# Self-attention block followed by top-2 routed gated experts

A Trainium2 kernel in raw Bass, and a series of changes to it. Each change is traced through the code, then its result is given.

The kernel takes 8 images as 4 pairs: PE, ScalarE and VectorE compute self-attention per pair, and GpSimd scatters the normalised token rows into per-expert regions of `xs`. The rows are then taken in 39 slots of 128 rows, grouped into 10 quads; SP loads each quad's rows and expert weights, PE runs six `up` steps and one `down`, ScalarE applies Silu and VectorE multiplies. A slot's expert and row number are computed in three phases, as pairs become known, and SP reads them from `table`. PSUM banks are reused between the stages, `weights` has 12 slots and `x_in` has 4. All order between engines, and between dependent VectorE instructions, comes from explicit semaphore counts.

## The inputs

The reference program's inputs, by name, type and shape:

~~~text
x: float32 [8, 64, 16, 16]
L0_conv_w_kq: float32 [32, 64]
L0_conv_b_kq: float32 [32]
L0_conv_w_v: float32 [32, 64]
L0_conv_b_v: float32 [32]
L0_conv_w_o: float32 [64, 32]
L0_conv_b_o: float32 [64]
L0_ffn_router_w: float32 [8, 64]
L0_ffn_w1: float32 [8, 682, 64]
L0_ffn_w2: float32 [8, 64, 682]
L0_ffn_w3: float32 [8, 682, 64]
~~~

## The kernel

This version passes the check below. Parts that the changes do not touch are left out, as marked.

~~~python
from contextlib import ExitStack
import concourse.bass as bass
from concourse import mybir
F32 = mybir.dt.float32
BF16 = mybir.dt.bfloat16
I32 = mybir.dt.int32
U32 = mybir.dt.uint32
ALU = mybir.AluOpType
ACT = mybir.ActivationFunctionType
AX = mybir.AxisListType
B, C, N = 8, 64, 256
CK = 32
E, H = 8, 682
K_TOP = 2
P = 128
TILES = B * N // P
BLK = 512
TPB = N // P
QUARTERS = 4
EPS = (1e-6, 1e-5)
PAIRS = B // 2
TPP = 2 * TPB
TX = E + C
UW = E + TX
UX = UW + 1
SUB = P
QUAD = 4
CAP = B * N
NS = E + (K_TOP * CAP - 1) // SUB
NQ = -(-NS // QUAD)
MOST = CAP // SUB
KNOWN = (2, 3, PAIRS)
PHASES = len(KNOWN)
OPENED = (0, 8, 16, NS)
assert all(OPENED[p + 1] <= -(-(K_TOP * 2 * N * KNOWN[p] - E * (SUB - 1)) // SUB) for p in range(PHASES - 1))
RW = C + 1
ID = C
FULL = H // P
TAIL = H - FULL * P
TAIL_AT = FULL * P
TAIL_W = C + TAIL
HP = TAIL_AT + TAIL_W
CHUNKS = FULL + 1
WW = HP + CHUNKS * C
STEPS = CHUNKS
PARK = K_TOP * CAP
YROWS = PARK + NS * SUB
WQUADS = 3
WSLOTS = WQUADS * QUAD
XRING = 4
RING = 4
ZW = E * CAP * RW // (QUARTERS * P * 8)
def metaformer(nc, x_tok, projections, value_output, experts, xs, ys, out):
    with ExitStack() as ctx:
        def sb(name, shape, dt=F32):
            return ctx.enter_context(nc.sbuf_tensor(name, shape, dt))
        def sem(name):
            return ctx.enter_context(nc.semaphore(name))
        psum = ctx.enter_context(nc.psum_tensor("psum", [P, 8, BLK], F32))
# ... lines 60 to 187 left out
        S_BANK, T_BANK, K_BANK, U_BANK = psum[:, 0:4, 0:N], bank[4][:, 0:N], bank[4][:, N:2 * N], bank[5][:, 0:4 * UW]
        RANK_BANK, PT_BANK = bank[5][:, 4 * UW:4 * UW + (TPP + 1) * E], bank[6]
        O_BANK = (bank[7], bank[5][:, 4 * UW + (TPP + 1) * E:])
        H1_BANK, H3_BANK, Y_BANK, X_BANK, R_BANK = bank[0:2], (bank[3], bank[4], bank[2]), bank[5], bank[6], bank[7]
        TAIL_BANKS = psum[:, 1:3, 0:2 * SUB]
        TABLES = 9 + PHASES
        CONST_DMAS = 2
        def members(i):
            return range(min(QUAD, NS - QUAD * i))
# ... lines 197 to 204 left out
        def pair(p):
            return slice(TPP * p, TPP * (p + 1))
# ... lines 207 to 214 left out
        def all_scattered(engine):
            for r in range(RING):
                engine.wait_ge(y_scattered[r], 16 * sum(len(members(i)) for i in range(r, NQ, RING)))
        def load_results(engine, q):
            by_token = ys[0:PARK, :].rearrange("(p t k) c -> p t k c", t=TILES, k=K_TOP)
            engine.dma_start(y_in[:, quarter(q), :, :], by_token[:, quarter(q), :, :]).then_inc(y_loaded[q], 16)
        def store(engine, q, h):
# ... lines 222 to 226 left out
        def _(sp):
            early = (slice(0, TPP), slice(TPP, TILES))
            sp.dma_start(x_sb[:, early[0], :], x_tok[:, early[0], :]).then_inc(x_loaded[0], 16)
            sp.dma_start(vo[:], value_output).then_inc(consts_loaded, 16)
            sp.dma_start(proj[:], projections).then_inc(consts_loaded, 16)
            sp.dma_start(x_sb[:, early[1], :], x_tok[:, early[1], :]).then_inc(x_loaded[1], 16)
            sp.wait_ge(zeros_made, 1)
            for q in range(QUARTERS):
                part = xs[E * CAP // QUARTERS * q:E * CAP // QUARTERS * (q + 1), :]
                sp.dma_start(part.rearrange("(p r) c -> p (r c)", p=P).rearrange("p (r z) -> p r z", z=ZW),
                             zeros[:].unsqueeze(1).to_broadcast([P, 8, ZW])).then_inc(xs_cleared, 16)
            def load_weights(i, owners):
                if i >= WQUADS:
                    sp.wait_ge(hid_used, i - WQUADS + 1)
                for h in members(i):
                    slot = (QUAD * i + h) % WSLOTS
                    sp.dma_start(weights[:, slot, :], experts[bass.ds(owners[h], 1)].rearrange("o p c -> p (o c)")
                                 ).then_inc(w_loaded[slot], 16)
            def owners_of(i):
                return [sp.value_load(table[0:1, 0, QUAD * i + h:QUAD * i + h + 1], min_val=0, max_val=E - 1)
                        for h in members(i)]
            def rows_of(i):
                return [sp.value_load(table[0:1, 1, QUAD * i + h:QUAD * i + h + 1], min_val=0, max_val=E * CAP - SUB)
                        for h in members(i)]
            def load_rows(i, at):
                if i >= XRING:
                    sp.wait_ge(y_row_ready, i - XRING + 1)
                    sp.wait_ge(x_paired, i - XRING + 1)
                for h in members(i):
                    sp.dma_start(x_in[:, i % XRING, h, :], xs[bass.ds(at[h], SUB), :]).then_inc(x_in_loaded[i % XRING], 16)
            def landed(p):
                sp.wait_ge(dispatched[p], 16 * TPP * K_TOP * (KNOWN[p] - (KNOWN[p - 1] if p else 0)))
            sp.wait_ge(table_ready, 1)
            load_weights(0, owners_of(0))
            early_rows, second_owners = [rows_of(0), rows_of(1)], owners_of(1)
# ... lines 262 to 265 left out
            for p in range(1, PHASES):
                sp.wait_ge(table_ready, p + 1)
                for i in quads_of(p):
                    at = rows_of(i)
                    if i == quads_of(p)[0]:
                        landed(p)
# ... lines 272 to 276 left out
            for q in range(QUARTERS):
                store(sp, q, 0)
            sp.wait_ge(stored, 16 * 2 * QUARTERS)
        @block.gpsimd
        def _(pool):
# ... lines 282 to 291 left out
            def add_biases(p):
# ... lines 293 to 295 left out
                nc.gpsimd.tensor_tensor(x_base[:, pair(p), E:], x_sb[:, pair(p), :],
                                        bias_x[:, E:].unsqueeze(1).to_broadcast([P, TPP, C]), ALU.add).then_inc(x_based, 1)
            def t_deviation(p):
                pool.wait_ge(moments_t_ready, p + 1)
                nc.gpsimd.tensor_scalar(variance_t[:, pair(p)], moments_t[:, pair(p), 1], EPS[1], None,
                                        ALU.add).then_inc(variance_t_ready, 1)
                pool.wait_ge(variance_t_ready, p + 1)
                nc.gpsimd.tensor_tensor(rstd_t[:, pair(p)], variance_t[:, pair(p)], neg_half[:, pair(p)],
                                        ALU.pow).then_inc(rstd_t_ready, 1)
            def scatter_row(p, at):
                if at % K_TOP == 0:
                    pool.wait_ge(tn_ready, TPP * p + at // K_TOP + 1)
                if at == 0:
                    pool.wait_ge(pos_ready, p + 1)
                    if p == 0:
                        pool.wait_ge(xs_cleared, 16 * QUARTERS)
                nc.gpsimd.indirect_dma_start(
                    xs, bass.IndirectOffsetOnAxis(ap=pos[:, p, at:at + 1], axis=0),
                    xrows[:, TPP * p + at // K_TOP, at % K_TOP, :], None).then_inc(dispatched[phase_of(p)], 16)
            def scatter_result(j):
                i, h = divmod(j, QUAD)
# ... lines 317 to 338 left out
            nc.gpsimd.affine_select(out=before[:], in_=ones[:], compare_op=ALU.is_gt, fill=0.0, base=0,
                                    pattern=[[1, P]], channel_multiplier=-1).then_inc(tables_made, 1)
            count_up(xrows[:].bitcast(I32)[:, :, :, ID], [[K_TOP, TILES], [1, K_TOP]], 0, TILES * K_TOP)
            count_up(base[:], [[CAP, E]], 0, 0)
            count_up(steps_sub[:], [[SUB, MOST]], SUB, 0)
            for p in range(PHASES):
                count_up(slot_at[:, OPENED[p]:OPENED[p + 1]], [[SUB, OPENED[p + 1] - OPENED[p]]], 0, 0)
            count_up(slot_no[:], [[1, 1]], 0, 1)
            count_up(y_row[:], [[SUB, NS]], PARK, 1)
            nc.gpsimd.affine_select(out=upto[:], in_=upto[:], compare_op=ALU.is_ge, fill=0.0, base=0,
                                    pattern=[[1, E], [-1, E]], channel_multiplier=0).then_inc(tables_made, 1)
            add_biases(0)
            add_biases(1)
            inverse_deviation(3)
            add_biases(2)
            add_biases(3)
            pool.wait_ge(tables_made, TABLES)
            t_deviation(0)
            for p in range(PAIRS):
                for at in range(TPP * K_TOP):
                    if p == 0 and at == TPP * K_TOP - 2 or p == 2 and at == TPP:
                        t_deviation(p + 1)
                    scatter_row(p, at)
                if p == 1:
                    t_deviation(2)
            for j in range(NS):
                scatter_result(j)
        @block.scalar
        def _(act):
            def normalise(p):
                act.wait_ge(scale_ready, 2 * (p + 1))
                for m in range(2):
                    for i in range(TPB):
                        t = TPP * p + TPB * m + i
                        ins = nc.scalar.activation(xn[:, p, i, m, :], x_sb[:, t, :], ACT.Identity,
                                                   bias=shift_x[:, t:t + 1], scale=rstd[:, t:t + 1])
                ins.then_inc(xn_ready, 1)
            def xT_copy(p):
                act.wait_ge(xT_done, p + 1)
                if p >= 2:
                    act.wait_ge(u_done, p - 1)
                nc.scalar.copy(xT[:, p % 2, :], T_BANK).then_inc(xT_ready, 1)
            def kq_copy(p):
                act.wait_ge(kq_done, p + 1)
                if p >= 2:
                    act.wait_ge(sim_done, p - 1)
                nc.scalar.activation(kq[:, p % 2, :], K_BANK, ACT.Identity, bias=bk).then_inc(kq_ready, 1)
            def u_copy(p):
                act.wait_ge(u_done, p + 1)
                nc.scalar.copy(u_sb[:, pair(p), 0:UW].rearrange("p (m i) c -> p i m c", i=TPB),
                               U_BANK.rearrange("p (i m c) -> p i m c", i=TPB, c=UW)).then_inc(u_ready, 1)
            def exponentials(b):
                act.wait_ge(max_ready, b + 1)
                if b >= 2:
                    act.wait_ge(probsT_done, b - 1)
                for i in range(2):
                    ins = nc.scalar.activation(probs[:, b % 2, i, :], S_BANK[:, 2 * (b % 2) + i, :], ACT.Exp,
                                               bias=neg_max[:, b, i:i + 1])
                ins.then_inc(probs_ready, 1)
            def probsT_copy(b):
                act.wait_ge(probsT_done, b + 1)
                if b >= 2:
                    act.wait_ge(attn_done, b - 1)
                nc.scalar.copy(probsT[:, b % 2, :, :], PT_BANK[:].rearrange("p (j n) -> p j n", n=N)
                               ).then_inc(probsT_ready, 1)
            nc.scalar.preload_act_table(ACT.Exp)
            act.wait_ge(consts_loaded, 16 * CONST_DMAS)
            normalise(0)
            xT_copy(0)
            kq_copy(0)
            normalise(1)
            exponentials(0)
            xT_copy(1)
            exponentials(1)
            u_copy(0)
            probsT_copy(0)
            kq_copy(1)
            probsT_copy(1)
            normalise(2)
            xT_copy(2)
            kq_copy(2)
            exponentials(2)
            exponentials(3)
            normalise(3)
            for p in range(1, PAIRS):
                probsT_copy(2 * p)
                probsT_copy(2 * p + 1)
                u_copy(p)
                if p + 2 < PAIRS:
                    xT_copy(p + 2)
                    kq_copy(p + 2)
                if p + 1 < PAIRS:
                    exponentials(2 * p + 2)
                    exponentials(2 * p + 3)
                if p + 2 == PAIRS:
                    nc.scalar.preload_act_table(ACT.Silu)
            def columns(i):
                act.wait_ge(x_turned, i + 1)
                if i >= 2:
                    act.wait_ge(h3_done, STEPS * (i - 1))
                nc.scalar.copy(live(i, x_cols[:, i % 2, :]), live(i, X_BANK)).then_inc(x_cols_ready, 1)
            def silu(g):
                i, s = divmod(g, STEPS)
                act.wait_ge(h1_done, g + 1)
                if g >= 3:
                    act.wait_ge(hid_done, g - 2)
                if s < FULL:
                    nc.scalar.activation(live(i, act_sb[:, g % 3, :]), live(i, H1_BANK[g % 2]), ACT.Silu
                                         ).then_inc(silu_done, 1)
                else:
                    act.wait_ge(h3_done, g + 1)
                    nc.scalar.activation(act_sb[0:TAIL, g % 3, :].rearrange("p (k n) -> p k n", k=2),
                                         TAIL_BANKS[C:C + TAIL], ACT.Silu).then_inc(silu_done, 1)
            def y_copy(i):
                act.wait_ge(hid_used, i + 1)
                if i >= 2:
                    act.wait_ge(y_turned, i - 1)
                n = len(members(i))
                whole, odd = P * (n // 2), C * (n % 2)
                ins = nc.scalar.copy(y_cols[:, i % 2, 0:whole], Y_BANK[:, 0:whole])
                if odd:
                    ins = nc.scalar.copy(y_cols[0:odd, i % 2, whole:whole + P], Y_BANK[0:odd, whole:whole + P])
                ins.then_inc(y_copied, 1)
            columns(0)
            for i in range(NQ):
                if i >= 1:
                    y_copy(i - 1)
                for s in range(STEPS):
                    silu(STEPS * i + s)
                    if s == (3 if i == 0 else 0) and i + 1 < NQ:
                        columns(i + 1)
            y_copy(NQ - 1)
            nc.scalar.preload_act_table(ACT.Exp)
            act.wait_ge(shifted, 1)
            nc.scalar.activation(expo[:], shift[:], ACT.Exp).then_inc(exponents, 1)
            all_scattered(act)
            for q in range(1, QUARTERS, 2):
                load_results(act, q)
            for q in range(QUARTERS):
                if q >= 2:
                    store(act, q - 2, 1)
                act.wait_ge(result_turned, q + 1)
                nc.scalar.copy(result[:, images(q), :], bank[q][:, 0:N].rearrange("p (b n) -> p b n", n=P)
                               ).then_inc(result_ready, 1)
            store(act, QUARTERS - 2, 1)
            store(act, QUARTERS - 1, 1)
        @block.vector
        def _(dve):
            steps = [0]
            def chain(ins):
                steps[0] += 1
                ins.then_inc(dve_step, 1)
                dve.wait_ge(dve_step, steps[0])
            def x_statistics(p):
                for t in range(TPP * p, TPP * (p + 1)):
                    ins = nc.vector.bn_stats(parts[:, 0, t, :], x_sb[:, t, :])
                chain(ins)
# ... lines 496 to 504 left out
            def x_logits(p):
# ... lines 506 to 510 left out
                nc.vector.tensor_tensor(x_base[:, pair(p), 0:E], x_base[:, pair(p), 0:E],
                                        bias_x[:, 0:E].unsqueeze(1).to_broadcast(dims), ALU.add).then_inc(logits_ready, 1)
            def row_max(b):
                dve.wait_ge(sim_done, b // 2 + 1)
                at = 2 * (b % 2)
                nc.vector.tensor_reduce(neg_max[:, b, :], S_BANK[:, at:at + 2, :], AX.X, ALU.max, negate=True
                                        ).then_inc(max_ready, 1)
            def residual(b):
                o = O_BANK[b % 2][:, 0:2 * (TX + 1)].rearrange("p (i c) -> p i c", c=TX + 1)
                dve.wait_ge(attn_done, b + 1)
                nc.vector.reciprocal(inv_sum[:, b, :], o[:, :, TX]).then_inc(sum_inverted, 1)
                dve.wait_ge(logits_ready, b // 2 + 1)
                dve.wait_ge(x_based, b // 2 + 1)
                dve.wait_ge(sum_inverted, b + 1)
                for i in range(TPB):
                    ins = nc.vector.scalar_tensor_tensor(out=rows[:, TPB * b + i, 0:TX], in0=o[:, i, 0:TX],
                                                         scalar=inv_sum[:, b, i:i + 1], in1=x_base[:, TPB * b + i, :],
                                                         op0=ALU.mult, op1=ALU.add)
                ins.then_inc(t_ready, 1)
            def tops(b):
                dve.wait_ge(t_ready, b + 1)
                for t in range(TPB * b, TPB * (b + 1)):
                    ins = nc.vector.max(out=sorted8[:, t, :], in_=rows[:, t, 0:E])
                chain(ins)
                for t in range(TPB * b, TPB * (b + 1)):
                    ins = nc.vector.max_index(out=index8[:, t, :], in_max=sorted8[:, t, :], in_values=rows[:, t, 0:E])
                chain(ins)
            def choose(p):
                if p == 0:
                    dve.wait_ge(tables_made, TABLES)
                dims = [P, TPP, K_TOP, E]
                nc.vector.tensor_tensor(chosen[:, pair(p), :, :],
                                        order[:].unsqueeze(1).unsqueeze(1).to_broadcast(dims),
                                        index8[:, pair(p), 0:K_TOP].unsqueeze(3).to_broadcast(dims),
                                        ALU.is_equal).then_inc(chosen_ready, 1)
                dve.wait_ge(chosen_ready, p + 1)
                nc.vector.tensor_tensor(taken[:, pair(p), :], chosen[:, pair(p), 0, :], chosen[:, pair(p), 1, :],
                                        ALU.add).then_inc(taken_ready, 1)
            def t_statistics(p):
                dve.wait_ge(t_ready, 2 * (p + 1))
                for t in range(TPP * p, TPP * (p + 1)):
                    ins = nc.vector.bn_stats(parts[:, 1, t, :], rows[:, t, E:TX])
                chain(ins)
                for t in range(TPP * p, TPP * (p + 1)):
                    ins = nc.vector.bn_aggr(moments_t[:, t, :], parts[:, 1, t, :])
                ins.then_inc(moments_t_ready, 1)
            def normalise_t(p):
                dve.wait_ge(rstd_t_ready, p + 1)
                for t in range(TPP * p, TPP * (p + 1)):
                    ins = nc.vector.tensor_scalar(xrows[:, t, :, 0:C], rows[:, t:t + 1, E:TX].to_broadcast([P, K_TOP, C]),
                                                  moments_t[:, t, 0:1], rstd_t[:, t:t + 1], ALU.subtract, ALU.mult)
                    ins.then_inc(tn_ready, 1)
            def carry_on(p):
                dve.wait_ge(taken_ready, p + 1)
                if p >= 1:
                    dve.wait_ge(carry_ready, p)
                with nc.allow_low_precision(reason="counts: whole and below 2^8"):
                    chain(nc.vector.tensor_reduce(in_pair[:], taken[:, pair(p), :].rearrange("p t e -> p e t"), AX.X, ALU.add))
                nc.vector.tensor_tensor(carry[:, p + 1, :], carry[:, p, :], in_pair[:], ALU.add).then_inc(carry_ready, 1)
            def positions(p):
                dve.wait_ge(rank_done, p + 1)
                rank = RANK_BANK[:, 0:TPP * E].rearrange("p (t e) -> p t e", e=E)
                nc.vector.tensor_tensor(place[:, p % 2, :, :, :], chosen[:, pair(p), :, :],
                                        rank.unsqueeze(2).to_broadcast([P, TPP, K_TOP, E]), ALU.mult).then_inc(rank_read, 1)
                dve.wait_ge(rank_read, p + 1)
                with nc.allow_low_precision(reason="row numbers: whole and below 2^24"):
                    nc.vector.tensor_reduce(pos[:, p, :].rearrange("p (t c) -> p t c", c=K_TOP), place[:, p % 2, :, :, :],
                                            AX.X, ALU.add).then_inc(pos_ready, 1)
                for k in range(PHASES):
                    if KNOWN[k] == p + 1:
                        nc.vector.tensor_tensor(taken_by[:, k, :], RANK_BANK[:, TPP * E:(TPP + 1) * E], base[:],
                                                ALU.subtract).then_inc(counts_ready, 1)
            def subtiles_of_experts(p):
                dve.wait_ge(counts_ready, p + 1)
                last = p == PHASES - 1
                dims = [P, E, MOST]
                chain(nc.vector.scalar_tensor_tensor(out=over[:], in0=taken_by[:, p, :].unsqueeze(2).to_broadcast(dims),
                                                     scalar=float(SUB - 1) if last else 0.0,
                                                     in1=steps_sub[:].unsqueeze(1).to_broadcast(dims),
                                                     op0=ALU.add, op1=ALU.is_ge))
                chain(nc.vector.tensor_reduce(full[:], over[:], AX.X, ALU.add))
                if p > 0:
                    chain(nc.vector.tensor_tensor(full[:], full[:], used[:, p - 1, :], ALU.subtract))
                chain(nc.vector.tensor_tensor(upto_full[:], upto[:], full[:].unsqueeze(1).to_broadcast([P, E, E]),
                                              ALU.mult))
                chain(nc.vector.tensor_reduce(ends[:], upto_full[:], AX.X, ALU.add))
            def owners_of_slots(p):
                own = slice(OPENED[p], OPENED[p + 1])
                n = OPENED[p + 1] - OPENED[p]
                chain(nc.vector.tensor_scalar(given[:], ends[:], float(SUB), None, ALU.mult))
                end = given[:, 0:E - 1].unsqueeze(1).to_broadcast([P, n, E - 1])
                chain(nc.vector.tensor_tensor(passed[:, own, :], slot_at[:, own].unsqueeze(2).to_broadcast([P, n, E - 1]),
                                              end, ALU.is_ge))
                chain(nc.vector.tensor_reduce(owner[:, own], passed[:, own, :], AX.X, ALU.add))
                nc.vector.tensor_copy(table[:, 0, own], owner[:, own]).then_inc(dve_step, 1)
                steps[0] += 1
                chain(nc.vector.tensor_tensor(starts[:, own, :], passed[:, own, :], end, ALU.mult))
                chain(nc.vector.tensor_reduce(first[:, own], starts[:, own, :], AX.X, ALU.max))
                chain(nc.vector.tensor_tensor(row_at[:, own], slot_at[:, own], first[:, own], ALU.subtract))
            def rows_of_slots(p):
                own = slice(OPENED[p], OPENED[p + 1])
                n = OPENED[p + 1] - OPENED[p]
                all_e = [P, n, E]
                if p == 0:
                    nc.vector.scalar_tensor_tensor(out=table[:, 1, own], in0=owner[:, own], scalar=float(CAP),
                                                   in1=row_at[:, own], op0=ALU.mult, op1=ALU.add).then_inc(table_ready, 1)
                    return
                chain(nc.vector.scalar_tensor_tensor(out=begin[:], in0=used[:, p - 1, :], scalar=float(SUB), in1=base[:],
                                                     op0=ALU.mult, op1=ALU.add))
                chain(nc.vector.tensor_tensor(of_owner[:, own, :], order[:].unsqueeze(1).to_broadcast(all_e),
                                              owner[:, own].unsqueeze(2).to_broadcast(all_e), ALU.is_equal))
                chain(nc.vector.tensor_tensor(starts_e[:, own, :], of_owner[:, own, :],
                                              begin[:].unsqueeze(1).to_broadcast(all_e), ALU.mult))
                chain(nc.vector.tensor_reduce(owned[:, own], starts_e[:, own, :], AX.X, ALU.add))
                chain(nc.vector.tensor_tensor(owned[:, own], owned[:, own], row_at[:, own], ALU.add))
                nc.vector.tensor_scalar(table[:, 1, own], owned[:, own], float(E * CAP - SUB), None, ALU.min
                                        ).then_inc(table_ready, 1)
            def used_up(p):
                chain(nc.vector.tensor_scalar(given[:], ends[:], float(OPENED[p + 1] - OPENED[p]), None, ALU.min))
                before_ = slice(0, E - 1)
                if p == 0:
                    chain(nc.vector.tensor_copy(used[:, p, :], given[:]))
                else:
                    chain(nc.vector.tensor_tensor(used[:, p, :], used[:, p - 1, :], given[:], ALU.add))
                chain(nc.vector.tensor_tensor(used[:, p, 1:], used[:, p, 1:], given[:, before_], ALU.subtract))
# ... lines 636 to 685 left out
            row_max(0)
            row_max(1)
            x_statistics(3)
            dve.wait_ge(biases_ready, 1)
            x_logits(0)
            scales(3)
            def pair_up(i):
                slot, n = i % XRING, len(members(i))
                dve.wait_ge(x_in_loaded[slot], landed_in(i))
                if i >= 2:
                    dve.wait_ge(x_turned, i - 1)
                nc.vector.tensor_copy(x_pairs[:, i % 2, 0:n, :, :], x_in[:, slot, 0:n, 0:C].unsqueeze(2)
                                      .to_broadcast([P, n, 2, C])).then_inc(x_paired, 1)
                own = slice(QUAD * i, QUAD * i + n)
                ids = x_in[:, slot, 0:n, ID].bitcast(I32)
                if own.stop <= OPENED[PHASES - 1]:
                    nc.vector.tensor_copy(y_row[:, own], ids).then_inc(y_row_ready, 1)
                else:
                    dve.wait_ge(keep_ready, 1)
                    nc.vector.copy_predicated(y_row[:, own], keep[:, own], ids).then_inc(y_row_ready, 1)
            for p in range(PAIRS):
                if p == KNOWN[0]:
                    subtiles_of_experts(0)
                    owners_of_slots(0)
                    rows_of_slots(0)
                if p >= 1:
                    x_logits(p)
                if 1 <= p < PAIRS - 1:
                    row_max(2 * p + 2)
                    row_max(2 * p + 3)
                residual(2 * p)
                tops(2 * p)
                residual(2 * p + 1)
                t_statistics(p)
                tops(2 * p + 1)
                choose(p)
                carry_on(p)
                if p == PAIRS - 1:
                    used_up(0)
                    subtiles_of_experts(1)
                positions(p)
                normalise_t(p)
                if p == 0:
                    row_max(2)
                    row_max(3)
            pair_up(0)
            def multiply(g):
                i, s = divmod(g, STEPS)
                dve.wait_ge(silu_done, g + 1)
                dve.wait_ge(h3_done, g + 1)
                if i >= 2:
                    dve.wait_ge(hid_used, i - 1)
                if s < FULL:
                    nc.vector.tensor_tensor(live(i, hid[:, i % 2, s, :]), live(i, H3_BANK[g % 3]),
                                            live(i, act_sb[:, g % 3, :]), ALU.mult).then_inc(hid_done, 1)
                else:
                    nc.vector.tensor_tensor(hid[0:TAIL, i % 2, s, :].rearrange("p (k n) -> p k n", k=2), TAIL_BANKS[0:TAIL],
                                            act_sb[0:TAIL, g % 3, :].rearrange("p (k n) -> p k n", k=2),
                                            ALU.mult).then_inc(hid_done, 1)
            def results(i):
                dve.wait_ge(y_turned, i + 1)
                if i >= RING:
                    dve.wait_ge(y_scattered[i % RING], 16 * sum(len(members(k)) for k in range(i % RING, i, RING)))
                n = len(members(i))
                nc.vector.tensor_copy(y_out[:, i % RING, 0:n, :], R_BANK[:, 0:C * n].rearrange("p (h c) -> p h c", c=C)
                                      ).then_inc(y_out_ready, 1)
            def tables_between(i, s):
                if (i, s) == (0, 1):
                    owners_of_slots(1)
                elif (i, s) == (0, 2):
                    pair_up(1)
                    rows_of_slots(1)
                elif (i, s) == (0, 5):
                    used_up(1)
                    subtiles_of_experts(2)
                elif (i, s) == (1, 1):
                    owners_of_slots(2)
                elif (i, s) == (1, 3):
                    rows_of_slots(2)
                elif (i, s) == (1, 5):
                    occupancy(2)
                elif (i, s) == (3, 4):
                    gate_shifts()
            for i in range(NQ):
                for s in range(STEPS):
                    multiply(STEPS * i + s)
                    if s == 0 and i >= 1:
                        results(i - 1)
                    tables_between(i, s)
                if i + 2 < NQ:
                    pair_up(i + 2)
            results(NQ - 1)
            weigh()
            dve.wait_ge(gates_ready, 1)
            for q in range(QUARTERS):
                dve.wait_ge(y_loaded[q], 16)
                nc.vector.tensor_tensor(weighted[:, quarter(q), :, :], y_in[:, quarter(q), :, :],
                                        gates[:, quarter(q), :].unsqueeze(3).to_broadcast([P, TILES // QUARTERS, K_TOP, C]),
                                        ALU.mult).then_inc(y_weighted, 1)
                dve.wait_ge(y_weighted, q + 1)
# ... lines 786 to 788 left out
        def _(pe):
            def transpose_x(p):
                pe.wait_ge(xn_ready, p + 1)
                if p >= 1:
                    pe.wait_ge(kq_ready, p)
                for i in range(TPB):
                    ins = nc.tensor.transpose(T_BANK[:, P * i:P * (i + 1)], xn[:, p, i, :, :], ident[:])
                ins.then_inc(xT_done, 1)
            def key_query(p):
                pe.wait_ge(xT_ready, p + 1)
                nc.tensor.matmul(K_BANK, wk, xT[:, p % 2, :], start=True, stop=True).then_inc(kq_done, 1)
            def value_out(p):
                if p >= 1:
                    pe.wait_ge(u_ready, p)
                    pe.wait_ge(t_ready, 2 * p)
                    pe.wait_ge(rank_read, p)
                    pe.wait_ge(counts_ready, sum(k <= p for k in KNOWN))
                for i in range(TPB):
                    ins = nc.tensor.matmul(U_BANK[:, 2 * UW * i:2 * UW * (i + 1)], xT[:, p % 2, P * i:P * (i + 1)], wu_x[:],
                                           start=True, stop=True)
                ins.then_inc(u_done, 1)
            def similarity(p):
                pe.wait_ge(kq_ready, p + 1)
                if p >= 1:
                    pe.wait_ge(probs_ready, 2 * p)
                for g in range(4):
                    part, i = slice(CK * g, CK * (g + 1)), g % 2
                    ins = nc.tensor.matmul(S_BANK[:, g, :], kq[part, p % 2, P * i:P * (i + 1)], kq[part, p % 2, :],
                                           start=True, stop=True)
                ins.then_inc(sim_done, 1)
            def transpose_probs(b):
                pe.wait_ge(probs_ready, b + 1)
                if b >= 1:
                    pe.wait_ge(probsT_ready, b)
                for i in range(2):
                    for j in range(2):
                        ins = nc.tensor.transpose(PT_BANK[:, N * j + P * i:N * j + P * (i + 1)],
                                                  probs[:, b % 2, i, P * j:P * (j + 1)], ident[:])
                ins.then_inc(probsT_done, 1)
            def attend(b):
                pe.wait_ge(probsT_ready, b + 1)
                pe.wait_ge(u_ready, b // 2 + 1)
                if b >= 2:
                    pe.wait_ge(t_ready, b - 1)
                for i in range(2):
                    for j in range(2):
                        ins = nc.tensor.matmul(O_BANK[b % 2][:, (TX + 1) * i:(TX + 1) * (i + 1)],
                                               probsT[:, b % 2, j, P * i:P * (i + 1)], u_sb[:, 2 * b + j, E:],
                                               start=(j == 0), stop=(j == 1))
                ins.then_inc(attn_done, 1)
            def rank(p):
                if p == 0:
                    pe.wait_ge(tables_made, TABLES)
                else:
                    pe.wait_ge(carry_ready, p)
                    pe.wait_ge(rank_read, p)
                    pe.wait_ge(counts_ready, sum(k <= p for k in KNOWN))
                pe.wait_ge(u_ready, p + 1)
                pe.wait_ge(t_ready, 2 * (p + 1))
                pe.wait_ge(taken_ready, p + 1)
                first_, ranks = TPP * p, RANK_BANK[:, 0:TPP * E]
                nc.tensor.matmul(ranks, before[:], taken[:, pair(p), :], start=True, stop=False)
                for t in range(TPP - 1):
                    nc.tensor.matmul(ranks[:, E * (t + 1):], ones[:], taken[:, first_ + t:first_ + t + 1, :]
                                     .to_broadcast([P, TPP - 1 - t, E]), start=False, stop=False)
                if p + 1 in KNOWN:
                    sums = RANK_BANK[:, TPP * E:(TPP + 1) * E]
                    for t in range(first_, first_ + TPP):
                        nc.tensor.matmul(sums, ones[:], taken[:, t, :], start=False, stop=False)
                    nc.tensor.matmul(sums, ones[:], carry[:, p, :], start=False, stop=False)
                nc.tensor.matmul(ranks, ones[:], carry[:, p:p + 1, :].to_broadcast([P, TPP, E]),
                                 start=False, stop=True).then_inc(rank_done, 1)
# ... lines 861 to 871 left out
            nc.tensor.matmul(bank[6][:, 2 * UW:2 * UW + E], wuT[:, P:2 * P], wr[:], start=True, stop=True
                             ).then_inc(bias_logits_done, 1)
            key_query(0)
            similarity(0)
            transpose_x(1)
            pe.wait_ge(wu_ready, 2)
            value_out(0)
            pe.wait_ge(biases_ready, 1)
            transpose_probs(0)
            key_query(1)
            transpose_probs(1)
            attend(0)
            attend(1)
            similarity(1)
            transpose_x(2)
            key_query(2)
            rank(0)
            for p in range(1, PAIRS):
                transpose_probs(2 * p)
                if p >= 2:
                    rank(p - 1)
                transpose_probs(2 * p + 1)
                value_out(p)
                if p + 2 < PAIRS:
                    transpose_x(p + 2)
                if p + 1 < PAIRS:
                    similarity(p + 1)
                if p + 2 < PAIRS:
                    key_query(p + 2)
                attend(2 * p)
                attend(2 * p + 1)
            rank(PAIRS - 1)
            def turn_x(i):
                pe.wait_ge(x_paired, i + 1)
                if i == 0:
                    pe.wait_ge(probsT_ready, B)
                else:
                    pe.wait_ge(x_cols_ready, i)
                for h in members(i):
                    ins = nc.tensor.transpose(X_BANK[:, P * h:P * (h + 1)], x_pairs[:, i % 2, h, :, :], ident[:])
                ins.then_inc(x_turned, 1)
            def up(g):
                i, s = divmod(g, STEPS)
                if s == 0:
                    pe.wait_ge(x_cols_ready, i + 1)
                    for h in members(i):
# ... lines 918 to 923 left out
                for h in members(i):
# ... lines 925 to 931 left out
                    else:
# ... lines 933 to 938 left out
                        else:
                            second_ = ins
                first_.then_inc(h1_done, 1)
                second_.then_inc(h3_done, 1)
            def down(i):
                if i >= 1:
                    pe.wait_ge(y_copied, i)
                else:
                    pe.wait_ge(hid_cleared, 1)
                    pe.wait_ge(rank_read, PAIRS)
                    pe.wait_ge(counts_ready, PHASES)
                for s in range(STEPS):
                    pe.wait_ge(hid_done, STEPS * i + s + 1)
                    for h in members(i):
                        slot = (QUAD * i + h) % WSLOTS
                        at = SUB * h if s < FULL else tail_at(h)
                        ins = nc.tensor.matmul(Y_BANK[C * (h % 2):C * (h % 2 + 1), P * (h // 2):P * (h // 2 + 1)],
                                               weights[:, slot, HP + C * s:HP + C * (s + 1)], hid[:, i % 2, s, at:at + SUB],
                                               start=(s == 0 and h < 2), stop=(s == STEPS - 1), skip_group_check=True)
                ins.then_inc(hid_used, 1)
            def turn_y(i):
                pe.wait_ge(y_copied, i + 1)
                if i >= 1:
                    pe.wait_ge(y_out_ready, i)
                else:
                    pe.wait_ge(t_ready, B)
                n = len(members(i))
                for k in range(-(-n // 2)):
                    m = C * min(2, n - 2 * k)
                    ins = nc.tensor.transpose(R_BANK[:, P * k:P * k + m], y_cols[0:m, i % 2, P * k:P * (k + 1)], ident[0:m, 0:m])
                ins.then_inc(y_turned, 1)
            pe.wait_ge(probs_ready, B)
            pe.wait_ge(t_ready, B)
            turn_x(0)
            for i in range(NQ):
                for s in range(STEPS):
                    up(STEPS * i + s)
                    if s == (2 if i == 0 else 0) and i + 1 < NQ:
                        turn_x(i + 1)
                    if s == 0 and i >= 1:
                        turn_y(i - 1)
                down(i)
            turn_y(NQ - 1)
            pe.wait_ge(hid_done, STEPS * NQ)
            for b in range(B):
                at = P * (b % 2)
                for h in range(TPB):
                    nc.tensor.matmul(bank[b // 2][C * h:C * (h + 1), at:at + P], rows[:, TPB * b + h, E:TX], ident[:],
                                     start=(b % 2 == 0), stop=False)
            for q in range(QUARTERS):
                pe.wait_ge(summed, q + 1)
                for b in range(2 * q, 2 * (q + 1)):
                    at = P * (b % 2)
                    ins = nc.tensor.matmul(bank[q][:, at:at + P], total_y[:, tiles(b), :], ident[:],
                                           start=False, stop=(b % 2 == 1))
                ins.then_inc(result_turned, 1)
def kernel(**inputs):
# ... lines 996 to 1018 left out
    arrays = {
        "x_tok": a["x"].reshape(B, C, N // P, P).transpose(3, 0, 2, 1).reshape(P, TILES, C),
        "projections": np.concatenate([wk, wr, np.tile(a["L0_conv_b_kq"], 4)[:, None]], axis=1),
# ... lines 1022 to 1026 left out
    args = [nc.dram_tensor(k, v.shape, F32, kind="ExternalInput").ap() for k, v in arrays.items()]
    out = nc.dram_tensor("out", (B, C, N), F32, kind="ExternalOutput").ap()
    xs = nc.dram_tensor("xs", (E * CAP, RW), F32).ap()
    ys = nc.dram_tensor("ys", (YROWS, C), F32).ap()
# ... lines 1031 to 1034 left out
~~~

## The check

Each version is built for the chip and then run in the instruction-level simulator with its race detector on. The run must end, and the outputs must be finite and agree with the reference within bounds. A version can fail by a data race (a PSUM bank conflict among them), a semaphore race, a deadlock, NaN or inf, wrong values, a read of memory that it has not written, or a refusal by the build. The simulator fills memory that was never written with NaN and refuses most reads of bytes that still belong to an earlier tile.

## Change 1, to the kernel above

~~~diff
--- before.py
+++ after.py
@@ -239,6 +239,8 @@
                 if i >= WQUADS:
                     sp.wait_ge(hid_used, i - WQUADS + 1)
                 for h in members(i):
+                    if i >= WQUADS and h > 0:
+                        sp.wait_ge(h1_done, STEPS * (i - WQUADS + 1) + h)
                     slot = (QUAD * i + h) % WSLOTS
                     sp.dma_start(weights[:, slot, :], experts[bass.ds(owners[h], 1)].rearrange("o p c -> p (o c)")
                                  ).then_inc(w_loaded[slot], 16)
@@ -356,7 +358,7 @@
             t_deviation(0)
             for p in range(PAIRS):
                 for at in range(TPP * K_TOP):
-                    if p == 0 and at == TPP * K_TOP - 2 or p == 2 and at == TPP:
+                    if p == 0 and at == TPP * K_TOP - 2 or p == 2 and at == K_TOP:
                         t_deviation(p + 1)
                     scatter_row(p, at)
                 if p == 1:
@@ -417,21 +419,18 @@
             normalise(2)
             xT_copy(2)
             kq_copy(2)
-            exponentials(2)
-            exponentials(3)
             normalise(3)
             for p in range(1, PAIRS):
+                exponentials(2 * p)
                 probsT_copy(2 * p)
-                probsT_copy(2 * p + 1)
                 u_copy(p)
                 if p + 2 < PAIRS:
                     xT_copy(p + 2)
+                exponentials(2 * p + 1)
+                probsT_copy(2 * p + 1)
+                if p + 2 < PAIRS:
                     kq_copy(p + 2)
-                if p + 1 < PAIRS:
-                    exponentials(2 * p + 2)
-                    exponentials(2 * p + 3)
-                if p + 2 == PAIRS:
-                    nc.scalar.preload_act_table(ACT.Silu)
+            nc.scalar.preload_act_table(ACT.Silu)
             def columns(i):
                 act.wait_ge(x_turned, i + 1)
                 if i >= 2:
@@ -465,7 +464,7 @@
                     y_copy(i - 1)
                 for s in range(STEPS):
                     silu(STEPS * i + s)
-                    if s == (3 if i == 0 else 0) and i + 1 < NQ:
+                    if s == (1 if i == 0 else 0) and i + 1 < NQ:
                         columns(i + 1)
             y_copy(NQ - 1)
             nc.scalar.preload_act_table(ACT.Exp)
@@ -710,25 +709,27 @@
                     rows_of_slots(0)
                 if p >= 1:
                     x_logits(p)
-                if 1 <= p < PAIRS - 1:
-                    row_max(2 * p + 2)
-                    row_max(2 * p + 3)
                 residual(2 * p)
                 tops(2 * p)
                 residual(2 * p + 1)
                 t_statistics(p)
+                if p + 1 < PAIRS:
+                    row_max(2 * p + 2)
                 tops(2 * p + 1)
                 choose(p)
                 carry_on(p)
                 if p == PAIRS - 1:
+                    pair_up(0)
+                positions(p)
+                if p == PAIRS - 1:
                     used_up(0)
                     subtiles_of_experts(1)
-                positions(p)
+                    owners_of_slots(1)
+                    rows_of_slots(1)
+                    pair_up(1)
                 normalise_t(p)
-                if p == 0:
-                    row_max(2)
-                    row_max(3)
-            pair_up(0)
+                if p + 1 < PAIRS:
+                    row_max(2 * p + 3)
             def multiply(g):
                 i, s = divmod(g, STEPS)
                 dve.wait_ge(silu_done, g + 1)
@@ -750,12 +751,7 @@
                 nc.vector.tensor_copy(y_out[:, i % RING, 0:n, :], R_BANK[:, 0:C * n].rearrange("p (h c) -> p h c", c=C)
                                       ).then_inc(y_out_ready, 1)
             def tables_between(i, s):
-                if (i, s) == (0, 1):
-                    owners_of_slots(1)
-                elif (i, s) == (0, 2):
-                    pair_up(1)
-                    rows_of_slots(1)
-                elif (i, s) == (0, 5):
+                if (i, s) == (0, 5):
                     used_up(1)
                     subtiles_of_experts(2)
                 elif (i, s) == (1, 1):
@@ -885,21 +881,19 @@
             similarity(1)
             transpose_x(2)
             key_query(2)
-            rank(0)
             for p in range(1, PAIRS):
+                rank(p - 1)
                 transpose_probs(2 * p)
-                if p >= 2:
-                    rank(p - 1)
-                transpose_probs(2 * p + 1)
                 value_out(p)
                 if p + 2 < PAIRS:
                     transpose_x(p + 2)
+                attend(2 * p)
+                transpose_probs(2 * p + 1)
+                if p + 2 < PAIRS:
+                    key_query(p + 2)
+                attend(2 * p + 1)
                 if p + 1 < PAIRS:
                     similarity(p + 1)
-                if p + 2 < PAIRS:
-                    key_query(p + 2)
-                attend(2 * p)
-                attend(2 * p + 1)
             rank(PAIRS - 1)
             def turn_x(i):
                 pe.wait_ge(x_paired, i + 1)
@@ -973,7 +967,7 @@
             for i in range(NQ):
                 for s in range(STEPS):
                     up(STEPS * i + s)
-                    if s == (2 if i == 0 else 0) and i + 1 < NQ:
+                    if s == (1 if i == 0 else 0) and i + 1 < NQ:
                         turn_x(i + 1)
                     if s == 0 and i >= 1:
                         turn_y(i - 1)
~~~

The change reorders the pair loops on four engines, moves phase-1 tables and both first `pair_up` calls earlier, and adds `h1_done` waits in `load_weights`. Two things are to be checked: whether the new orders of `row_max`, `exponentials`, `transpose_probs`, `attend` and `similarity` leave no cycle of waits, and whether `pair_up(0)` and `pair_up(1)` wait only on loads that can complete by then.

On PE, `similarity(p + 1)` now ends turn p, after `attend(2 * p + 1)`, and `rank(p)` opens the next turn. On VectorE, `t_statistics(p)` needs `attend(2 * p + 1)`, and `row_max(2 * p + 2)` needs `sim_done` p + 2; both stand before `rank(p)`. `choose(p)` then raises `taken_ready` to p + 1, `rank(p)` runs, and `positions(p)` and `normalise_t(p)` let `row_max(2 * p + 3)` through. `normalise_t(p)` needs `t_deviation(p)`, fed by `t_statistics(p)`. ACT takes the even image's `exponentials` and `probsT_copy`, `u_copy`, then the odd image, the order in which PE transposes, runs `value_out` and attends. Each wait points to earlier work, so no cycle arises.

`pair_up(0)` and `pair_up(1)` wait for the rows of quads 0 and 1, both in phase 0 because `OPENED[1]` is 8. Their row numbers, `early_rows`, follow `table_ready` 1, raised in turn 2. `KNOWN[0]` is 2, so `landed(0)` means 16 scatters, those of pairs 0 and 1, queued on GpSimd before the moved `t_deviation(3)`. `load_rows` waits on nothing for i < 4. Nothing behind the two calls is needed. The `h1_done` counts, at most step 2 of quad i - 2, need the weights of quad i - 2 and the rows of quad i - 1, which SP loads before quad i's weights.

Verdict: it passes the check.

Result: the version passed the check.

## Change 2, on top of change 1

~~~diff
--- before.py
+++ after.py
@@ -239,8 +239,6 @@
                 if i >= WQUADS:
                     sp.wait_ge(hid_used, i - WQUADS + 1)
                 for h in members(i):
-                    if i >= WQUADS and h > 0:
-                        sp.wait_ge(h1_done, STEPS * (i - WQUADS + 1) + h)
                     slot = (QUAD * i + h) % WSLOTS
                     sp.dma_start(weights[:, slot, :], experts[bass.ds(owners[h], 1)].rearrange("o p c -> p (o c)")
                                  ).then_inc(w_loaded[slot], 16)
~~~

The change removes from `load_weights` the `h1_done` wait taken before each weight load after a quad's first, leaving the `hid_used` wait. Two things are to be checked: whether `hid_used` at `i - WQUADS + 1` covers every matmul read of the `weights` slots being overwritten, and whether each `w_loaded` count still identifies its own load when the loads are issued closer together.

`WSLOTS` is 12 and `slot = (QUAD * i + h) % WSLOTS`, so quad i overwrites the slots of quad i - 3: quad 3 takes slots 0 to 3 from quad 0, and quad 9, with three members, takes slots 0 to 2 from quad 6. PE reads them in that quad's six `up` steps and its `down`. `ins.then_inc(hid_used, 1)` sits on the last matmul of `down`, so a count of i - 2 means `down(i - 3)` has ended. The Trainium skill, page "TensorE: Matmul & The Clock Gate", states that matmuls complete in program order. Every read of the old weights is therefore over, and the wait stands before the loop over h, ahead of all the quad's weight DMAs.

`w_loaded[slot]` has one semaphore per slot. The loads now issued back to back, h = 0 to 3, go to different slots and add 16 to different semaphores. The next load on the same semaphore belongs to quad i + 3 and stays behind `hid_used` i + 1, after `down(i)`. The deleted wait separated only loads of different slots, so each count keeps its meaning.

Verdict: it passes the check.

Result: the version passed the check.

## Change 3, to the kernel above

~~~diff
--- before.py
+++ after.py
@@ -547,7 +547,6 @@
                 nc.vector.tensor_tensor(taken[:, pair(p), :], chosen[:, pair(p), 0, :], chosen[:, pair(p), 1, :],
                                         ALU.add).then_inc(taken_ready, 1)
             def t_statistics(p):
-                dve.wait_ge(t_ready, 2 * (p + 1))
                 for t in range(TPP * p, TPP * (p + 1)):
                     ins = nc.vector.bn_stats(parts[:, 1, t, :], rows[:, t, E:TX])
                 chain(ins)
~~~

The change removes the wait on `t_ready` at the head of `t_statistics`, so its `bn_stats` instructions follow `residual(2 * p + 1)` directly on the vector queue. Two things are to be checked: whether the `rows` tiles of image `2 * p` are complete through the wait in `tops(2 * p)`, and whether those of image `2 * p + 1` are complete before `bn_stats` reads them.

`residual(2 * p)` writes `rows` tiles 4p and 4p + 1 and raises `t_ready` to 2p + 1 with its last instruction. `tops(2 * p)` starts with `dve.wait_ge(t_ready, b + 1)`, which for b = 2p is that count. It stands on the vector queue before `t_statistics(p)`, so the first two `bn_stats` read finished tiles.

`residual(2 * p + 1)` writes tiles 4p + 2 and 4p + 3 and raises `t_ready` to 2p + 2. Its own waits, on `attn_done`, `logits_ready`, `x_based` and `sum_inverted`, all stand before these writes. The next instructions are the four `bn_stats` on `rows[:, t, E:TX]`, with no wait between; the next one for 2p + 2 is in `tops(2 * p + 1)`, behind them. The Trainium skill, page "VectorE: DVE Perf Modes", states that a same-engine read-after-write is not safe by program order. It also measures that one intervening instruction removes the stale read, and three intervene for each tile here, but the check asks for a wait. From p = 0 on, `bn_stats` reads `rows` unordered against `residual(2 * p + 1)`: a data race.

Verdict: it fails with a data race.

Result: the version failed with a data race.

~~~text
RaceCondition: Single-core race (core 0)
READ(rows) without proper synchronization with prior op WRITE(rows) which is DVE instruction #62, but this READ is only synchronized with DVE instructions through #61.
Prior Instruction I-1981 : DVE TensorScalarPtr wait:S[sum_inverted]>=2 out=[dt.float32@rows_set+144:[[1152, 128], [1, 72]]] in=[dt.float32@psum_set+2920:[[4096, 128], [1, 72]], dt.float32@inv_sum_set+2:[[16, 128], [1, 1]], dt.float32@x_base_set+144:[[1152, 128], [1, 72]]] op0=AluOpType.mult reverse0=False op1=AluOpType.add reverse1=False apply_transpose=False is_tensor_scalar_addr=False is_scalar_tensor_tensor=True is_tensor_tensor_scan=False negate_second_output=False 
Current Instruction I-1985 : DVE BNStats out=[dt.float32@parts_set+108:[[192, 128], [1, 6]]] in=[dt.float32@rows_set+152:[[1152, 128], [1, 64]]] 
~~~
